# A change to a kernel

A Trainium2 kernel in raw Bass. Each change is traced through the code before it is run; then its result is given, and at the end why.

## The inputs

From the reference program:

~~~python
kernel_name = 'mk_early_fusion_d2_tok_img256_r4_02622d'
~~~

The reference program's inputs, by name, type and shape:

~~~text
x: float32 [8, 3, 64, 64]
txt: float32 [8, 77, 64]
L0_tok_ln1_g: float32 [192]
L0_tok_ln1_b: float32 [192]
L0_tok_W1: float32 [192, 64]
L0_tok_b1: float32 [64]
L0_tok_ln2_g: float32 [64]
L0_tok_ln2_b: float32 [64]
L0_tok_Wp1: float32 [64, 64]
L0_tok_bp1: float32 [64]
L0_tok_lnp_g: float32 [64]
L0_tok_lnp_b: float32 [64]
L0_tok_Wp2: float32 [64, 64]
L0_tok_bp2: float32 [64]
L0_attn_ln_g: float32 [64]
L0_attn_ln_b: float32 [64]
L0_attn_w_qkv: float32 [64, 768]
L0_attn_w_out: float32 [256, 64]
L0_attn_b_out: float32 [64]
L0_attn_res_kernel: float32 [8, 1, 33, 1]
L0_ffn_Wr: float32 [64, 8]
L0_ffn_br: float32 [8]
L0_ffn_ln_g: float32 [8, 64]
L0_ffn_ln_b: float32 [8, 64]
L0_ffn_W1: float32 [8, 64, 256]
L0_ffn_b1: float32 [8, 256]
L0_ffn_W2: float32 [8, 256, 64]
L0_ffn_b2: float32 [8, 64]
L1_attn_e: float32 [4, 512, 64]
L1_attn_p: float32 [512, 64]
L1_attn_ln_scale: float32 [64]
L1_attn_W_q: float32 [8, 64, 64]
L1_attn_W_k: float32 [8, 64, 64]
L1_attn_W_v: float32 [8, 64, 64]
L1_attn_W_o: float32 [64, 512]
L1_attn_gamma: float32 [1, 8, 1, 1]
L1_ffn_sW1: float32 [64, 64]
L1_ffn_sb1: float32 [64]
L1_ffn_sW2: float32 [64, 128]
L1_ffn_sb2: float32 [128]
L1_ffn_sW3: float32 [128, 64]
L1_ffn_sb3: float32 [64]
L1_ffn_eW1: float32 [4, 64, 128]
L1_ffn_eb1: float32 [4, 128]
L1_ffn_eW2: float32 [4, 128, 64]
L1_ffn_eb2: float32 [4, 64]
L1_ffn_eW3: float32 [4, 64, 64]
L1_ffn_eb3: float32 [4, 64]
L1_ffn_gW: float32 [64, 4]
L1_ffn_gb: float32 [4]
~~~

## The kernel

This version passes the check below. Parts that the changes do not touch are left out, as marked.

~~~python
import itertools
from contextlib import ExitStack
import numpy as np
import concourse.bass as bass
from concourse import mybir
F32 = mybir.dt.float32
F32R = mybir.dt.float32r
ALU = mybir.AluOpType
ACT = mybir.ActivationFunctionType
AX = mybir.AxisListType
B = 8
D = 64
# ... lines 13 to 23 left out
BP = B // 2
# ... lines 25 to 34 left out
NP = 270
TT = 90
# ... lines 37 to 103 left out
def program(nc, xpatch, txt, w1, ln1, vec, mat, wide, const, taps, out):
    with ExitStack() as ctx:
        def sb(name, shape, dt=F32):
            return ctx.enter_context(nc.sbuf_tensor(name, shape, dt))
        sems = {}
        def sem(name):
            if name not in sems:
                sems[name] = nc.alloc_semaphore(name=name)
            return sems[name]
# ... lines 113 to 116 left out
        PS = ctx.enter_context(nc.psum_tensor("PS", [128, 8, 512], F32))
        CO = sb("CO", [128, C_W])
# ... lines 119 to 124 left out
        ident = CO[:, C_ID:C_ID + 128]
# ... lines 126 to 141 left out
        first = ExitStack()
        def fs(name, shape, dt=F32):
            return first.enter_context(nc.sbuf_tensor(name, shape, dt))
# ... lines 145 to 150 left out
        def spin(n, bank=7, low=0):
# ... lines 152 to 159 left out
        def warm(function, n=0):
            nc.scalar.activation(WU[:, n:n + 1], CO[0:1, 0:1], function)
        S = ExitStack()
        def ts(name, shape, dt=F32):
            return S.enter_context(nc.sbuf_tensor(name, shape, dt))
# ... lines 165 to 190 left out
        with nc.Block() as block:
# ... lines 192 to 215 left out
            def _(act):
# ... lines 217 to 243 left out
                nc.scalar.copy(CB[:, 0:1], PS[:, 3, 0:1]).then_inc(sem("b1"), 1)
# ... lines 245 to 253 left out
                nc.scalar.copy(CB[:, 1:2], PS[:, 6, 0:1]).then_inc(sem("bp1"), 1)
# ... lines 255 to 307 left out
            def _(pe):
# ... lines 309 to 372 left out
                def spread(n, c, bank):
                    for g, cols in enumerate(spans):
                        last = nc.tensor.matmul(PS[:, bank, cols], AW[:, n, c, 2 * g:2 * g + 2, :].rearrange("p a d -> p (a d)"),
                                                ident[0:TA, 0:TA], start=True, stop=True)
# ... lines 377 to 388 left out
            def _(dve):
# ... lines 390 to 402 left out
                v.tensor_tensor(TC[:, :], PS[:, 2, 0:HC], TR[:, :], ALU.mult).then_inc(sem("t2_cent"), 1)
# ... lines 404 to 407 left out
                v.tensor_tensor(TN[:, :], TB[:, :], TR[:, :], ALU.mult).then_inc(sem("t2_done"), 1)
# ... lines 409 to 412 left out
                v.tensor_tensor(TN[:, :], TB[:, :], TR[:, :], ALU.mult).then_inc(sem("tp_done"), 1)
# ... lines 414 to 426 left out
                for c in range(2):
                    dve.wait_ge(sem("a_spread"), c + 1)
                    v.tensor_tensor(A2[:, c, :], AC[:, c, :], PS[:, 5 + c, 0:2 * U], ALU.mult).then_inc(sem("a_norm"), 1)
                    s = slice(2 * c, 2 * c + 2)
# ... lines 431 to 440 left out
                for c in range(2):
                    dve.wait_ge(sem("a_spread"), 3 + c)
                    v.tensor_tensor(pairwise(XL, c), AC[:, c, :], PS[:, 1 + c, 0:2 * U], ALU.mult)
        phase_over()
        S.close()
        KT = 2 * NT
        KS = BP * KT
        flat = AA[:, :, :, :].rearrange("p b h n -> p (b h n)")
        sizes = {"XM": BP * NP, "LSQ": BP * NP, "LCE": BP * NP, "LSW": KS * D, "WR": KS * E0, "RL": KS * E0, "RD": KS * E0,
                 "RT": KS * E0, "R1": KS * E0, "R2": KS * E0, "RE": KS * E0, "RM": 3 * KS, "LV": KS, "LST": 2 * KS}
        places = dict(zip(sizes, itertools.accumulate(sizes.values())))
        assert places["LST"] <= (B - 1) * H * SW
# ... lines 453 to 455 left out
        XM, LSQ, LCE = (within(n, 128, NP) for n in ("XM", "LSQ", "LCE"))
        LSW = within("LSW", TT, D)
        WR = flat[0:TT, places["WR"] - sizes["WR"]:places["WR"]]
        RL, RD, RT, R1, R2, RE = (within(n, TT, E0) for n in ("RL", "RD", "RT", "R1", "R2", "RE"))
        RM, LST = (within(n, TT, KS) for n in ("RM", "LST"))
        LV = flat[0:TT, places["LV"] - sizes["LV"]:places["LV"]]
        VARS, LOGITS = 6, 7
        def need(eng, *waits):
            for name, value in waits:
                if value > 0:
                    eng.wait_ge(sem(name), value)
        def tiles(g):
            return slice(g * TT, (g + 1) * TT)
        def centre(p, bank):
            return nc.tensor.matmul(PS[:, bank, 0:NP], CO[:, C_CEN:C_CEN + 128], HT[:, p, :], start=True, stop=True)
        def variances(p, bank, c):
            for g in range(NT):
                last = nc.tensor.matmul(PS[0:TT, bank, c + 2 * g:c + 2 * g + 2], LSQ[:, p, tiles(g)],
                                        CO[:, C_AVG:C_AVG + 2 * D:D], start=True, stop=True)
            return last
        def logits(p, weights, n, bank=LOGITS):
            for g in range(NT):
                c = (p * NT + g) * 2 * n
                last = nc.tensor.matmul(PS[0:TT, bank, c:c + 2 * n], LCE[:, p, tiles(g)], weights, start=True, stop=True)
            return last
        def spread(p, bank):
            for g in range(NT):
                k = p * KT + 2 * g
                last = nc.tensor.matmul(PS[:, bank, tiles(g)], LSW[:, k:k + 2, :].rearrange("p a d -> p (a d)"),
                                        ident[0:TT, 0:TT], start=True, stop=True)
# ... lines 486 to 488 left out
        def roots(dst, src, twice):
            return nc.scalar.activation(dst, src, ACT.Sqrt, scale=1.0 + EPS if twice else 1.0,
                                        bias=col(CO, C_EPS2 if twice else C_EPS, TT))
        def widened(p, n):
            k = slice(p * KT, (p + 1) * KT)
            return nc.scalar.copy(LSW[:, k, :], LST[:, n, k].unsqueeze(2).broadcast_to([TT, KT, D]))
        def normalised(p, bank):
            return nc.vector.tensor_tensor(XM[:, p, :], LCE[:, p, :], PS[:, bank, 0:NP], ALU.mult)
        def router_read(dve, tag, bias, n):
            L = RL[:, :, 0:n]
            nc.vector.tensor_tensor(L, PS[0:TT, LOGITS, 0:KS * n].rearrange("p (k n) -> p k n", n=n),
                                    LST[:, 0, :].unsqueeze(2).broadcast_to([TT, KS, n]), ALU.mult
                                    ).then_inc(sem(tag + "_read"), 1)
            dve.wait_ge(sem(tag + "_read"), 1)
            nc.vector.tensor_tensor(L, L, bias.unsqueeze(1).broadcast_to([TT, KS, n]), ALU.add
# ... lines 504 to 507 left out
            nc.vector.tensor_tensor(RD[:, :, 0:n], L, RM[:, 0, :].unsqueeze(2).broadcast_to([TT, KS, n]), ALU.subtract
                                    ).then_inc(sem(tag + "_sub"), 1)
        def router_dve(dve, tag, n, gates):
            v = nc.vector
            K = KS
# ... lines 513 to 517 left out
            wide = lambda x: x.unsqueeze(2).broadcast_to([TT, K, n])
            iota = CO[0:TT, C_IOTA:C_IOTA + n].unsqueeze(1).broadcast_to([TT, K, n])
            L, D_, T, O1, O2 = (x[:, :, 0:n] for x in (RL, RD, RT, R1, R2))
            top = RM[:, 0, :]
            for k, hot in enumerate((O1, O2)):
                step(v.tensor_tensor(T, L, wide(top), ALU.is_lt))
                step(v.scalar_tensor_tensor(out=T, in0=T, scalar=100.0, in1=iota, op0=ALU.mult, op1=ALU.add))
                step(v.tensor_reduce(RM[:, 1, :], T, AX.X, ALU.min))
                step(v.tensor_tensor(hot, iota, wide(RM[:, 1, :]), ALU.is_equal))
                if k == 0:
                    step(v.scalar_tensor_tensor(out=L, in0=hot, scalar=-1e30, in1=L, op0=ALU.mult, op1=ALU.add))
# ... lines 529 to 532 left out
            if gates:
                step(v.tensor_reduce(RM[:, 1, :], RE[:, :, 0:n], AX.X, ALU.add))
                step(v.reciprocal(RM[:, 2, :], RM[:, 1, :]))
                step(v.tensor_tensor(T, RE[:, :, 0:n], wide(RM[:, 2, :]), ALU.mult))
                v.tensor_tensor(D_, T, wide(RM[:, 2, :]), ALU.subtract).then_inc(sem(tag + "_gsub"), 1)
                dve.wait_ge(sem(tag + "_gexp"), 1)
            step(v.tensor_tensor(T, RE[:, :, 0:n], O1, ALU.mult))
            step(v.tensor_reduce(RM[:, 1, :], T, AX.X, ALU.add))
            step(v.reciprocal(RM[:, 2, :], RM[:, 1, :]))
            v.tensor_tensor(WR[:, 0:K * n].rearrange("p (k n) -> p k n", n=n), T, wide(RM[:, 2, :]), ALU.mult
                            ).then_inc(sem(tag + "_w"), 1)
        def ranked(dve, tag, pairs, bank, part):
            v = nc.vector
            k = slice(pairs[0] * KT, (pairs[-1] + 1) * KT)
# ... lines 547 to 554 left out
            wide = lambda x: x.unsqueeze(2).broadcast_to([TT, n, E0])
            iota = CO[0:TT, C_IOTA:C_IOTA + E0].unsqueeze(1).broadcast_to([TT, n, E0])
            L, T, O1, O2, apart = (x[:, k, :] for x in (RL, RT, R1, R2, RD))
            top, index, second = (RM[:, x, k] for x in range(3))
            def highest(hot, top):
                step(v.tensor_tensor(T, L, wide(top), ALU.is_lt))
                step(v.scalar_tensor_tensor(out=T, in0=T, scalar=100.0, in1=iota, op0=ALU.mult, op1=ALU.add))
                step(v.tensor_reduce(index, T, AX.X, ALU.min))
                step(v.tensor_tensor(hot, iota, wide(index), ALU.is_equal))
            if part == 0:
                step(v.tensor_tensor(L, PS[0:TT, bank, pairs[0] * KT * E0:(pairs[-1] + 1) * KT * E0].rearrange(
                    "p (k n) -> p k n", n=E0), wide(LST[:, 0, k]), ALU.mult))
                step(v.tensor_tensor(L, L, WI[0:TT, X_BR:X_BR + E0].unsqueeze(1).broadcast_to([TT, n, E0]), ALU.add))
                step(v.tensor_reduce(top, L, AX.X, ALU.max))
                highest(O1, top)
            else:
                step(v.scalar_tensor_tensor(out=L, in0=O1, scalar=-1e30, in1=L, op0=ALU.mult, op1=ALU.add))
                step(v.tensor_reduce(second, L, AX.X, ALU.max))
                highest(O2, second)
                step(v.tensor_tensor(apart, O1, O2, ALU.subtract))
                step(v.tensor_tensor(O1, O1, O2, ALU.add))
# ... lines 576 to 585 stand in the diff
            for p in range(BP):
                centre(p, p).then_inc(sem("h_centred"), 1)
            pe.wait_ge(sem("h_slide"), 2)
            for p in range(BP):
                pe.wait_ge(sem("h_squared"), p + 1)
                for g in range(NT):
                    k = p * KT + 2 * g
                    last = nc.tensor.matmul(PS[0:KS, VARS, 0:TT], SV[:, KS - 2 - k:2 * KS - 2 - k], LSQ[:, p, tiles(g)],
                                            start=k == 0, stop=k == KS - 2, skip_group_check=True)
            last.then_inc(sem("h_var"), 1)
            for p in range(BP):
                pe.wait_ge(sem("h_kept"), p + 1)
# ... lines 598 to 609 stand in the diff
                act.wait_ge(sem("h_centred"), p + 1)
# ... lines 611 to 634 stand in the diff
        VU = ts("VU", [128, 3, 2, H * DH])
        M3 = ts("M3", [NL, 2, 4])
        E3 = ts("E3", [NL, H, U])
        Z3 = ts("Z3", [NL, 4, H])
        P3 = ts("P3", [128, 2, H, NL])
        M1 = ts("M1", [UT, 4, 4])
        E1_ = ts("E1_", [UT, H, 2, NL])
        P1 = ts("P1", [UT, 2 * H, 128])
        Z1 = ts("Z1", [UT, 3, 2 * H])
# ... lines 644 to 671 left out
        SMALL = slice(0, DH)
# ... lines 673 to 682 left out
        with nc.Block() as block:
            @block.tensor
            def _(pe):
                def project(b):
                    if b > 1:
                        pe.wait_ge(sem("f_pt"), upto(b - 1, 2, 2))
                    elif b:
# ... lines 690 to 715 left out
                def scores3(b):
# ... lines 717 to 723 left out
                    for hh in range(2):
                        for r in range(4):
                            rows = slice(32 * r, 32 * r + 32)
# ... lines 727 to 729 left out
                def scores1(b):
# ... lines 731 to 735 left out
                    for hh in range(2):
                        for t in range(2):
                            for r in range(4):
                                rows = slice(32 * r, 32 * r + 32)
# ... lines 740 to 743 left out
                def turn3(b, t):
# ... lines 745 to 748 left out
                    for h in range(H):
                        last = nc.tensor.transpose(PS[0:UT, bank(b, 2 * t + h // 4), h % 4 * NL:(h % 4 + 1) * NL],
                                                   E3[:, h, t * UT:(t + 1) * UT], ident[0:NL, 0:NL])
# ... lines 752 to 762 left out
                def turn_weighed(b):
                    pe.wait_ge(sem("f_wx"), upto(b, 1, 1))
                    for hh in range(2):
                        last = nc.tensor.transpose(PS[0:NL, bank(b, 1), hh * 128:(hh + 1) * 128], WX[:, hh, :], ident)
                    last.then_inc(sem("f_w"), 1)
                def turn1(b):
                    pe.wait_ge(sem("f_p1"), upto(b, 1, 1))
                    pe.wait_ge(sem("f_w0"), upto(b, 1, 1))
                    for q in range(2):
                        for t in range(2):
                            for k in range(4):
                                h = 4 * q + k
                                c = h % 2 * U + t * UT
                                last = nc.tensor.transpose(PS[:, h // 2, c:c + UT], P1[:, 2 * h + t, :], ident[0:UT, 0:UT])
# ... lines 777 to 785 left out
                def ffn_bias_turned():
                    pe.wait_ge(sem("fb1_row"), 1)
                    for k in range(4):
                        last = nc.tensor.matmul(PS[:, TAIL, 4 * k:4 * k + 4], rows[:, k * 128:(k + 1) * 128], ident[:, 0:128:32],
# ... lines 790 to 822 left out
                def step(b, it, n):
                    for q in range(2):
# ... lines 825 to 827 left out
                        elif it:
# ... lines 829 to 871 left out
                FIRST = {1: lambda b: (project(b), values(b)), 3: scores3, 6: scores1, 8: lambda b: turn3(b, 0), 9: lambda b: turn3(b, 1),
# ... lines 873 to 1025 left out
            def _(act):
                def high(b):
                    if b > 2:
                        act.wait_ge(sem("f_v"), upto(b - 1, 1, 1))
                    nc.scalar.copy(XS[HALVES[b % 2], :], XAP[HALVES[b % 2], b // 2, :]).then_inc(sem("f_xh"), 1)
# ... lines 1031 to 1076 left out
                def attended(b):
# ... lines 1078 to 1080 left out
                    nc.scalar.copy(OC[:, :, :], PS[:, TAIL:TAIL + 2, 0:N]).then_inc(sem("f_oo"), 1)
# ... lines 1082 to 1089 left out
                FIRST = {1: query, 4: lambda b: (exps3(b, 0), exps3(b, 1)), 7: lambda b: exps1(b, 0), 8: lambda b: exps1(b, 1), 9: turned3, 10: weighed}
                PREPARED = {1: (9,), 4: (0, 10), 7: (1,), 8: (2,), 9: (3, 4), 10: (5,), 11: (6, 7)}
                def prepared(e):
                    if e == 0:
                        act.wait_ge(sem("fb1_mm"), 1)
                    if e == 10:
                        act.wait_ge(sem("wvo_mm"), 1)
                        nc.scalar.copy(WV[:, :], PS[:, TAIL + 1, :]).then_inc(sem("wvo"), 1)
# ... lines 1098 to 1102 left out
                def opened(b):
                    if b > 1:
                        act.wait_ge(sem("f_u"), upto(b - 2, 1, 1))
                    for q in range(2):
# ... lines 1107 to 1109 left out
                        nc.scalar.copy(ST[:, b % 2, 4 * q:4 * q + 4, SMALL], both[:, :, SMALL]).then_inc(sem("f_y0"), 1)
# ... lines 1111 to 1152 left out
                def rooted(pairs, bank):
                    k = slice(pairs[0] * KT, (pairs[-1] + 1) * KT)
                    act.wait_ge(sem("d_var"), pairs[-1] + 1)
                    for n, twice in enumerate((False, True)):
                        roots(LST[:, n, k], PS[0:TT, bank, k], twice).then_inc(sem("d_rooted"), 1)
# ... lines 1158 to 1173 left out
                def copied(p, part):
# ... lines 1175 to 1179 left out
                    if part:
                        nc.scalar.copy(dst, src).then_inc(sem("n_qk"), 1)
# ... lines 1182 to 1193 left out
                def other_half(p):
                    act.wait_ge(sem("n_sub"), p + 1)
                    nc.scalar.activation(EE[:, p % 2, :, :].rearrange("p (g r) n -> p r g n", r=4)[:, 2:4, :, :],
                                         DD[:, :, :, :], ACT.Exp).then_inc(sem("n_exp"), 1)
# ... lines 1198 to 1230 left out
            def _(pool):
# ... lines 1232 to 1276 left out
                def normalised(i):
                    p, own = i // 2, slice(i % 2 * H, (i % 2 + 1) * H)
                    pool.wait_ge(sem("n_zr"), p + 1)
                    pool.wait_ge(sem("n_e0"), p + 1)
                    nc.gpsimd.tensor_tensor(AA[0:NL, i, :, DH:LIVE], EE[:, p % 2, own, :],
                                            ZR[:, p % 2, own].unsqueeze(2).broadcast_to([NL, H, NL]),
                                            ALU.mult).then_inc(sem("n_a"), 1)
# ... lines 1284 to 1301 left out
            def _(dve):
# ... lines 1303 to 1329 left out
                def total3(b):
                    dve.wait_ge(sem("f_z3"), upto(b, 4, 1))
                    v.scalar_tensor_tensor(out=Z3[:, 2, :], in0=Z3[:, 0, :], scalar=float(COPIES - 1), in1=Z3[:, 1, :],
                                           op0=ALU.mult, op1=ALU.add).then_inc(sem("f_z3"), 1)
                    dve.wait_ge(sem("f_z3"), upto(b, 4, 2))
                    v.scalar_tensor_tensor(out=Z3[:, 3, :], in0=E3[:, :, U - 1], scalar=float(PAD - 1), in1=Z3[:, 2, :],
                                           op0=ALU.mult, op1=ALU.add).then_inc(sem("f_z3"), 1)
# ... lines 1337 to 1339 left out
                def total1(b):
                    e1 = E1_[:, :, :, :].rearrange("p h t n -> p (h t) n")
                    dve.wait_ge(sem("f_e1"), upto(b, 2, 2))
                    v.scalar_tensor_tensor(out=Z1[:, 1, :], in0=e1[:, :, 0], scalar=float(ZL - 1), in1=Z1[:, 0, :],
                                           op0=ALU.mult, op1=ALU.add).then_inc(sem("f_z1"), 1)
                def inverse1(b):
# ... lines 1346 to 1348 left out
                    if b < 2:
                        v.tensor_scalar(e1[:, :, 0], e1[:, :, 0], ROOT, None, ALU.mult).then_inc(sem("f_e10"), 1)
                def small(b):
                    dve.wait_ge(sem("f_w"), upto(b, 1, 1))
                    dve.wait_ge(sem("f_z3"), upto(b, 4, 4))
                    v.scalar_tensor_tensor(out=AA[0:NL, b, :, SMALL],
# ... lines 1355 to 1357 left out
                                           op0=ALU.mult, op1=ALU.mult).then_inc(sem("f_w0"), 1)
# ... lines 1359 to 1375 left out
                FIRST = {1: (key, value), 3: (top3,), 6: (top1, summed3, total3), 7: (inverse3,), 9: (total1, inverse1),
                         11: (small,)}
                def kept(p, bank):
                    dve.wait_ge(sem("d_squared"), p + 1)
                    v.tensor_copy(LCE[:, p, :], PS[:, bank, 0:NP]).then_inc(sem("d_kept"), 1)
# ... lines 1381 to 1383 left out
                def inverted():
                    k = slice(0, len(EARLY) * KT)
                    dve.wait_ge(sem("d_rooted"), 2)
                    v.reciprocal(LST[:, :, k], LST[:, :, k]).then_inc(sem("d_inv"), 1)
# ... lines 1388 to 1391 left out
                def rescaled():
                    for p in EARLY:
                        dve.wait_ge(sem("d_spread"), p + 1)
                        normalised(p, p).then_inc(sem("d_done"), 1)
                NORM = {2: (kept_early,), 7: (inverted,), 10: (ranked_first,),
                        11: (rescaled, lambda: ranked(dve, "d", EARLY, NORMS, 1))}
                def body(b):
                    for it in range(ITERS):
                        end = DH if it == ITERS - 1 else LIVE
                        for n in range(2):
                            for q in range(2):
                                own = slice(4 * q, 4 * q + 4)
                                if n == 0:
                                    dve.wait_ge(sem("f_m1"), upto(b, STEPS, 2 * it + q + 1))
                                    v.scalar_tensor_tensor(out=NN[:, own, 0:LIVE], in0=ST[:, b % 2, own, 0:LIVE], scalar=N_S,
                                                           in1=heads4(PS[:, PINV + q, 0:4 * SW])[:, :, 0:LIVE],
                                                           op0=ALU.mult, op1=ALU.add).then_inc(sem("f_n"), 1)
                                else:
                                    dve.wait_ge(sem("f_m2"), upto(b, STEPS, 2 * it + q + 1))
                                    dve.wait_ge(sem("f_td"), upto(b, STEPS, 2 * it + q + 1))
                                    v.scalar_tensor_tensor(out=ST[:, b % 2, own, 0:end],
                                                           in0=heads4(PS[:, PINV + q, 0:4 * SW])[:, :, 0:end],
                                                           scalar=S_M, in1=TD[:, own, 0:end],
                                                           op0=ALU.mult, op1=ALU.add).then_inc(sem("f_st"), 1)
# ... lines 1416 to 1445 left out
                def summed(i):
# ... lines 1447 to 1453 left out
                    v.scalar_tensor_tensor(out=z[:, 1, :], in0=e[:, :, 0], scalar=float(ZL - 1), in1=z[:, 0, :],
                                           op0=ALU.mult, op1=ALU.add).then_inc(sem("n_z"), 1)
                    dve.wait_ge(sem("n_z"), 3 * i + 2)
                    v.reciprocal(z[:, 2, :], z[:, 1, :]).then_inc(sem("n_z"), 1)
                    v.tensor_scalar(e[:, :, 0], e[:, :, 0], ROOT, None, ALU.mult).then_inc(sem("n_e0"), 1)
# ... lines 1459 to 1483 left out
                v.scalar_tensor_tensor(out=CX[:, 2:3], in0=CX[:, 1:2], scalar=1.0 / ROOT, in1=CX[:, 0:1],
                                       op0=ALU.mult, op1=ALU.max).then_inc(sem("n_top"), 1)
                dve.wait_ge(sem("n_top"), 3)
                v.tensor_scalar(CG[:, :], ident[0:DH, 0:DH], CX[:, 2:3], None, ALU.mult).then_inc(sem("n_diag"), 1)
# ... lines 1488 to 1493 left out
                v.tensor_scalar(RCK[:, :], RC[:, :], SIG, None, ALU.mult).then_inc(sem("n_rck"), 1)
# ... lines 1495 to 1507 left out
        S = ExitStack()
# ... lines 1509 to 1549 left out
        with nc.Block() as block:
# ... lines 1551 to 1777 left out
            def _(act):
# ... lines 1779 to 1784 left out
                def rooted(pairs):
                    need(act, ("f_lv", pairs[-1] + 1))
                    k = slice(pairs[0] * KT, (pairs[-1] + 1) * KT)
                    roots(LST[:, 0, k], LV[:, k], True).then_inc(sem("f_rooted"), 1)
# ... lines 1789 to 1802 left out
                def values(n):
                    need(act, ("d_v", n + 1), ("d_pv", UNITS * (n - 1)))
                    nc.scalar.copy(VM[:, n % 2, :, :], PS[:, MADE:MADE + 2, :]).then_inc(sem("d_vm"), 1)
                def rest(n):
                    need(act, ("d_l", n + 1), ("d_lk", n), ("d_pv", UNITS * (n - 1)))
                    nc.scalar.activation(LS[:, :], PS[:, MADE, 0:2 * D], ACT.Square).then_inc(sem("d_ls"), 1)
                    nc.scalar.copy(VR[:, n % 2, :, :], PS[:, MADE, 2 * D:4 * D].rearrange("p (t d) -> p t d", t=2)
                                   ).then_inc(sem("d_vr"), 1)
                def exps(b, m):
                    n = slot(b, m)
                    for k in range(2):
# ... lines 1814 to 1821 left out
                        nc.scalar.activation(e, e, ACT.Exp, scale=NG[:, g:g + 1]).then_inc(sem("d_e"), 1)
# ... lines 1823 to 1839 left out
                warm(ACT.Gelu)
                for s in range(STEPS):
# ... lines 1842 to 1853 left out
                    if s == LAG - 1:
                        for p in range(BP):
                            need(act, ("r_turned", p + 1), ("clear", 1))
                            nc.scalar.copy(WG[0:E0, p, :], PS[0:E0, 4 + p, 0:NP]).then_inc(sem("r_high"), 1)
# ... lines 1858 to 1866 left out
                warm(ACT.Exp)
# ... lines 1868 to 1873 left out
                warm(ACT.Sqrt)
                need(act, ("d_acc", B))
                own, other = HALVES[(B - 1) % 2], HALVES[B % 2]
                nc.scalar.copy(RU[own, :], RS[other, :]).then_inc(sem("d_turn"), 1)
            @block.vector
            def _(dve):
# ... lines 1880 to 1883 left out
                def centred(p, bank):
                    need(dve, ("f_squared", p + 1))
                    v.tensor_copy(LCE[:, p, :], PS[:, bank, 0:NP]).then_inc(sem("f_kept"), 1)
                def varied(p):
                    need(dve, ("f_var", p + 1))
                    v.tensor_copy(LV[:, p * KT:(p + 1) * KT], PS[0:TT, GATE + 1, 0:KT]).then_inc(sem("f_lv"), 1)
                def inverted(n, pairs):
                    need(dve, ("f_rooted", n))
                    k = slice(pairs[0] * KT, (pairs[-1] + 1) * KT)
                    v.reciprocal(LST[:, 0, k], LST[:, 0, k]).then_inc(sem("f_inv"), 1)
                def rescaled(p, bank):
                    need(dve, ("f_spread", p + 1), ("f_kept", p + 1))
                    normalised(p, bank).then_inc(sem("f_done"), 1)
# ... lines 1897 to 1899 left out
                def weighted(t):
                    p, q = divmod(t, PAIRS)
                    need(dve, ("m_y", t + 1), ("m_wb", t + 1), ("m_s", 3 * (p - 1) + 1 + q // 2 if p else 0))
                    v.scalar_tensor_tensor(out=YW[:, q, :, :], in0=PS[:, OUT:OUT + 2, 0:NP], scalar=WI[:, X_B2 + q:X_B2 + q + 1],
                                           in1=WB[:, t % 2, :, :], op0=ALU.add, op1=ALU.mult).then_inc(sem("m_yw"), 1)
# ... lines 1905 to 1950 left out
                last_pair = slice((BP - 1) * KT, BP * KT)
                v.reciprocal(LST[:, :, last_pair], LST[:, :, last_pair]).then_inc(sem("e_inv"), 1)
                need(dve, ("e_inv", 1), ("e_logit", 1))
                ranked(dve, "e", LATE, LOGITS, 0)
                ranked(dve, "e", LATE, LOGITS, 1)
                need(dve, ("e_spread", 1))
                normalised(BP - 1, 5).then_inc(sem("e_done"), 1)
                need(dve, ("r_tanh", 1))
                v.scalar_tensor_tensor(out=RT, in0=RD, scalar=0.5, in1=RM[:, 1, :].unsqueeze(2).broadcast_to([TT, KS, E0]),
                                       op0=ALU.mult, op1=ALU.mult).then_inc(sem("r_share"), 1)
                need(dve, ("r_share", 1))
                v.scalar_tensor_tensor(out=WR.rearrange("p (k n) -> p k n", n=E0), in0=R1, scalar=0.5, in1=RT,
                                       op0=ALU.mult, op1=ALU.add).then_inc(sem("r_w"), 1)
# ... lines 1964 to 2001 left out
            def _(pool):
                def spread_out(b):
                    i, o = divmod(b, 2)
                    need(pool, ("f_done", i + 1))
                    x = XM[HALVES[o], i, :]
                    for k, half in enumerate(HALVES):
                        nc.gpsimd.tensor_copy(XZ[k * D:k * D + D - 1, b, 0:N], x[0:D - 1, 0:N]).then_inc(sem("d_xa"), 1)
                        pool.wait_ge(sem("d_xa"), 2 * b + k + 1)
                    nc.gpsimd.tensor_copy(ZT[:, b, 32:64], XZ[:, b, 256:288]).then_inc(sem("d_x"), 1)
                    pool.wait_ge(sem("d_x"), b + 1)
# ... lines 2012 to 2039 left out
                spread_out(0)
                spread_out(1)
                for b in range(B - 1):
                    if b + 2 < B:
                        spread_out(b + 2)
# ... lines 2045 to 2048 left out
        S = ExitStack()
        H1 = ts("H1", [128, BP, E1, 2, NP])
        S1 = ts("S1", [128, BP, NP])
        S2 = ts("S2", [128, BP, 2, NP])
        H2 = ts("H2", [128, 2, 2, 2, NP])
        HF = ts("HF", [128, BP, NP])
        SV = ts("SV", [128, 2 * KS - 2])
        SR = ts("SR", [KS, KS, D])
        RQ = ts("RQ", [KS, TT])
        RR = ts("RR", [KS, TT])
        FH = ts("FH", [128, 2, NP])
        FT = ts("FT", [128, 2, NP])
        OS = ts("OS", [TT, BP, 2, NT, D])
        FIRST = ("first0", "first1", "shared1", "first2", "first3", "shared2")
        LATER = ("second0", "second1", "gate0", "gate1", "sum")
        BY_ACT = ("first0", "first2", "shared1", "second0", "second1", "flip")
        mixed = lambda a, b: [x for pair in itertools.zip_longest(a, b) for x in pair if x]
        stage = lambda names, p: [(name, p) for name in names]
        with_flip = lambda uses, p: uses[:2] + [("flip", p)] + uses[2:]
        ORDER = (stage(FIRST, 0) + stage(FIRST, 1) + [("turn", 0), ("turn", 1)]
                 + mixed(stage(FIRST, 2), stage(LATER, 0)) + with_flip(mixed(stage(FIRST, 3), stage(LATER, 1)), 0)
                 + with_flip(mixed(stage(LATER, 2), stage(LATER, 3)), 1) + [("flip", 2), ("flip", 3)])
        TURN = {use: n for n, use in enumerate(ORDER)}
        EMPTIED = {}
        for use in ORDER:
            who = "g_act" if use[0] in BY_ACT or (use[0] in FIRST and use[1] < 2) else "g_dve"
            EMPTIED[use] = (who, 1 + sum(name == who for name, _ in EMPTIED.values()))
        def filled(name, p):
            return "g_full", TURN[name, p] + 1
        def emptied(name, p):
            return EMPTIED[name, p]
        def banks(name, p):
            return 2 * (TURN[name, p] % 4)
        def put(eng, p, t, lo=0, hi=TT):
            eng.dma_start(out[2 * p:2 * p + 2, t * TT + lo:t * TT + hi, :].rearrange("b p d -> p b d"), OS[lo:hi, p, :, t, :]
                          ).then_inc(sem("g_put"), 16)
        REST = N - 2 * TT
        with nc.Block() as block:
# ... lines 2087 to 2097 left out
            @block.gpsimd
            def _(pool):
                nc.gpsimd.memset(SV[:, :], 0.0).then_inc(sem("h_slide"), 1)
                pool.wait_ge(sem("h_slide"), 1)
                nc.gpsimd.tensor_copy(SV[:, KS - 2:KS], CO[:, C_AVG:C_AVG + 2 * D:D]).then_inc(sem("h_slide"), 1)
                nc.gpsimd.tensor_copy(SR[:, :, :], ident[0:KS, 0:KS].unsqueeze(2).broadcast_to([KS, KS, D])
                                      ).then_inc(sem("h_slide"), 1)
                for p in range(BP):
                    nc.gpsimd.tensor_tensor(HF[:, p, :], HT[:, p, :], WI[:, X_SB3:X_SB3 + 1].broadcast_to([128, NP]),
                                            ALU.add).then_inc(sem("g_hf"), 1)
            @block.tensor
            def _(pe):
                def room(name, p):
                    n = TURN[name, p]
# ... lines 2112 to 2120 stand in the diff
                        need(pe, ("h_done", p + 1))
                    bank = room(f"first{e}", p)
                    for o, half in enumerate(HALVES):
                        for c in range(2):
                            w = W_E1 + e * 128 + c * D
                            last = nc.tensor.matmul(PS[c * D:(c + 1) * D, bank + o, 0:NP], MA[half, w:w + D], XM[half, p, :],
                                                    start=True, stop=True)
                    last.then_inc(sem("g_full"), 1)
                def shared1(p):
                    bank = room("shared1", p)
                    for half in HALVES:
                        last = nc.tensor.matmul(PS[half, bank, 0:NP], MA[half, W_S1:W_S1 + D], XM[half, p, :],
                                                start=True, stop=True)
                    last.then_inc(sem("g_full"), 1)
                def shared2(p):
                    need(pe, emptied("shared1", p))
                    bank = room("shared2", p)
                    for o, half in enumerate(HALVES):
                        for c in range(2):
                            w = W_S2 + c * D
                            last = nc.tensor.matmul(PS[c * D:(c + 1) * D, bank + o, 0:NP], MA[half, w:w + D], S1[half, p, :],
                                                    start=True, stop=True)
                    last.then_inc(sem("g_full"), 1)
                def part(p, q):
                    return 1 + (2 * p + q if p < 2 else 2 + 2 * q + p)
                def second(p, q, crossed):
# ... lines 2147 to 2149 left out
                    else:
                        need(pe, emptied(f"first{2 * q}", p), emptied(f"first{2 * q + 1}", p))
# ... lines 2152 to 2160 left out
                def gate(p, q):
                    need(pe, emptied("turn", p // 2))
# ... lines 2163 to 2169 left out
                def total(p):
                    need(pe, emptied("shared2", p))
# ... lines 2172 to 2188 left out
                def flip(p):
                    need(pe, emptied("sum", p))
                    bank = room("flip", p)
                    for t in range(NT):
                        last = nc.tensor.transpose(PS[0:TT, bank, t * 128:(t + 1) * 128], FT[:, p % 2, tiles(t)], ident)
                    last.then_inc(sem("g_full"), 1)
                def turn(k):
                    need(pe, ("k_w", 1))
                    bank = room("turn", k)
                    for m in range(2):
                        for o in range(2):
                            for g in range(NT):
                                c = (((2 * k + m) * NT + g) * 2 + o) * E1
                                last = nc.tensor.matmul(PS[o * D:o * D + E1, bank + m, tiles(g)], WR[:, c:c + E1],
                                                        ident[0:TT, 0:TT], start=True, stop=True, skip_group_check=True)
                    last.then_inc(sem("g_full"), 1)
                def firsts(p):
                    first(p, 0)
                    first(p, 1)
                    shared1(p)
                    first(p, 2)
                    first(p, 3)
                    shared2(p)
                def later_and_first(p, ahead):
                    second(p, 0, False)
                    first(ahead, 0)
                    second(p, 0, True)
                    if p:
                        flip(p - 1)
                    second(p, 1, False)
                    first(ahead, 1)
                    second(p, 1, True)
                    shared1(ahead)
                    gate(p, 0)
                    first(ahead, 2)
                    gate(p, 1)
                    first(ahead, 3)
# ... lines 2226 to 2238 stand in the diff
                later_and_first(0, 2)
                later_and_first(1, 3)
                for q in range(2):
                    for crossed in (False, True):
                        for p in (2, 3):
                            second(p, q, crossed)
                    if q == 0:
                        flip(1)
                for q in range(2):
# ... lines 2248 to 2254 left out
            def _(act):
                def first(p, e):
                    need(act, filled(f"first{e}", p))
                    bank = banks(f"first{e}", p)
                    nc.scalar.activation(H1[:, p, e, :, :], PS[:, bank:bank + 2, 0:NP], ACT.Relu,
                                         bias=WI[:, X_EB1 + e:X_EB1 + e + 1]).then_inc(sem("g_act"), 1)
                def shared1(p):
                    need(act, filled("shared1", p))
                    nc.scalar.activation(S1[:, p, :], PS[:, banks("shared1", p), 0:NP], ACT.Relu,
                                         bias=VE[:, V_SB1:V_SB1 + 1]).then_inc(sem("g_act"), 1)
# ... lines 2265 to 2271 left out
                def flip(p):
                    need(act, filled("flip", p))
                    nc.scalar.copy(OS[:, p, :, :, :], PS[0:TT, banks("flip", p), 0:NT * 128].rearrange(
                        "p (t b d) -> p b t d", t=NT, b=2)).then_inc(sem("g_act"), 1)
                def shared2(p):
                    need(act, filled("shared2", p))
                    bank = banks("shared2", p)
                    nc.scalar.activation(S2[:, p, :, :], PS[:, bank:bank + 2, 0:NP], ACT.Relu,
                                         bias=WI[:, X_SB2:X_SB2 + 1]).then_inc(sem("g_act"), 1)
                def later_and_first(p, ahead):
                    first(ahead, 0)
                    second(p, 0)
                    if p:
                        flip(p - 1)
                    second(p, 1)
# ... lines 2287 to 2293 stand in the diff
                need(act, ("k_sub", 1))
                nc.scalar.activation(RE[:, :, 0:E1], RD[:, :, 0:E1], ACT.Exp).then_inc(sem("k_exp"), 1)
                first(0, 2)
                first(0, 3)
                shared2(0)
                first(1, 0)
                first(1, 1)
                shared1(1)
                need(act, ("k_gsub", 1))
                nc.scalar.activation(RE[:, :, 0:E1], RD[:, :, 0:E1], ACT.Exp).then_inc(sem("k_gexp"), 1)
                first(1, 2)
                first(1, 3)
                shared2(1)
                for k in range(2):
                    need(act, filled("turn", k))
                    for m in range(2):
                        nc.scalar.copy(WG[0:E1, 2 * k + m, :], PS[0:E1, banks("turn", k) + m, 0:NP]).then_inc(sem("k_high"), 1)
# ... lines 2311 to 2323 left out
            def _(dve):
                v = nc.vector
                def first(p, e):
                    need(dve, filled(f"first{e}", p))
                    bank = banks(f"first{e}", p)
                    v.tensor_scalar(H1[:, p, e, :, :], PS[:, bank:bank + 2, 0:NP], WI[:, X_EB1 + e:X_EB1 + e + 1], 0.0,
                                    ALU.add, ALU.max).then_inc(sem("g_dve"), 1)
                def shared2(p):
                    need(dve, filled("shared2", p))
                    bank = banks("shared2", p)
                    v.tensor_scalar(S2[:, p, :, :], PS[:, bank:bank + 2, 0:NP], WI[:, X_SB2:X_SB2 + 1], 0.0,
                                    ALU.add, ALU.max).then_inc(sem("g_dve"), 1)
                def gate(p, q):
                    need(dve, filled(f"gate{q}", p), emptied(f"second{q}", p))
                    bank = banks(f"gate{q}", p)
                    v.tensor_tensor(H2[:, p % 2, q, :, :], PS[:, bank:bank + 2, 0:NP], H2[:, p % 2, q, :, :], ALU.mult
# ... lines 2340 to 2349 left out
                def turn(k):
                    bank = banks("turn", k)
# ... lines 2352 to 2355 left out
                def later_and_first(p, ahead):
                    first(ahead, 1)
                    gate(p, 0)
                    gate(p, 1)
                    first(ahead, 3)
                    total(p)
                    shared2(ahead)
                norm_dve(dve, "k", WI[0:TT, X_GB:X_GB + E1], E1)
                router_dve(dve, "k", E1, True)
                turn(0)
                turn(1)
# ... lines 2367 to 2433 left out
~~~

## The check

Each version is built for the chip and then run in the instruction-level simulator with its race detector on. The run must end, and the outputs must be finite and agree with the reference within bounds. A version can fail by a data race, a semaphore race, a deadlock, NaN or inf, wrong values, a read of memory that it has not written, or a refusal by the build. The simulator fills memory that was never written with NaN and refuses most reads of bytes that still belong to an earlier tile. The race detector takes semaphore waits and drains, with what follows from them, as order. Queue order serves between TensorE's matmuls and transposes, except in the row-tile case below; on another engine it does not order a compute instruction's write after an earlier compute instruction's read, whatever the distance. It also counts as data races, when nothing orders them, two engines on one PSUM bank and 32-partition quadrant, reads included; two matmuls from different row tiles of one tiling mode into one bank and quadrant; and two Pool instructions in which different Q7 cores both read or both write the same 16 partitions, the cores being counted from each operand's start partition. A wait on an engine's compute instruction covers its earlier compute instructions. Most reads of SBUF or PSUM bytes last written under another tensor's name are refused, padding included.

## Change 1, to the kernel above

~~~diff
--- before.py
+++ after.py
@@ -576,10 +576,13 @@
                 step(v.tensor_tensor(top, top, second, ALU.subtract), "_gap")
         FIRST_PART = 7
         EARLY, LATE = range(BP - 1), range(BP - 1, BP)
+        SPREAD = [(4, 0), (5, 0), (6, 0), (LOGITS, 128)]
+        TURNED = slice(416, 416 + KS)
         def spread_rows(p):
+            bank, c = SPREAD[p]
             for g in range(NT):
                 k = p * KT + 2 * g
-                last = nc.tensor.matmul(PS[:, 4 + p % 2, tiles(g)], SR[:, k:k + 2, :].rearrange("p a d -> p (a d)"),
+                last = nc.tensor.matmul(PS[:, bank, c + g * TT:c + (g + 1) * TT], SR[:, k:k + 2, :].rearrange("p a d -> p (a d)"),
                                         RR[0:KS, :], start=True, stop=True)
             return last
         def norm_pe(pe, weights, n):
@@ -598,12 +601,8 @@
                 logits(p, weights, n).then_inc(sem("h_logit"), 1)
             pe.wait_ge(sem("h_inv"), 1)
             pe.wait_ge(sem("h_slide"), 3)
-            spread_rows(0).then_inc(sem("h_spread"), 1)
-            nc.tensor.transpose(PS[0:TT, VARS, 128:128 + KS], RR[0:KS, :], ident[0:KS, 0:KS]).then_inc(sem("h_turned"), 1)
-            spread_rows(1).then_inc(sem("h_spread"), 1)
-        def norm_pe_last(pe):
-            for p in range(2, BP):
-                pe.wait_ge(sem("h_done"), p - 1)
+            nc.tensor.transpose(PS[0:TT, LOGITS, TURNED], RR[0:KS, :], ident[0:KS, 0:KS]).then_inc(sem("h_turned"), 1)
+            for p in range(BP):
                 spread_rows(p).then_inc(sem("h_spread"), 1)
         def norm_act(act):
             for p in range(BP):
@@ -611,24 +610,27 @@
                 squares(p, p).then_inc(sem("h_squared"), 1)
             act.wait_ge(sem("h_var"), 1)
             nc.scalar.activation(RQ[0:KS, :], PS[0:KS, VARS, 0:TT], ACT.Sqrt, bias=col(CO, C_EPS, KS)).then_inc(sem("h_rooted"), 1)
+            warm(ACT.Exp)
+            act.wait_ge(sem("h_turned"), 1)
+            nc.scalar.copy(LST[:, 0, :], PS[0:TT, LOGITS, TURNED]).then_inc(sem("h_lst"), 1)
         def norm_dve(dve, router, bias, n):
             for p in range(BP):
                 dve.wait_ge(sem("h_squared"), p + 1)
                 nc.vector.tensor_copy(LCE[:, p, :], PS[:, p, 0:NP]).then_inc(sem("h_kept"), 1)
             dve.wait_ge(sem("h_rooted"), 1)
             nc.vector.reciprocal(RR[0:KS, :], RQ[0:KS, :]).then_inc(sem("h_inv"), 1)
-            dve.wait_ge(sem("h_spread"), 1)
-            dve.wait_ge(sem("h_kept"), 1)
-            normalised(0, 4).then_inc(sem("h_done"), 1)
-            dve.wait_ge(sem("h_turned"), 1)
-            nc.vector.tensor_copy(LST[:, 0, :], PS[0:TT, VARS, 128:128 + KS]).then_inc(sem("h_lst"), 1)
+            spread_out(dve, 0)
+            spread_out(dve, 1)
             dve.wait_ge(sem("h_lst"), 1)
             dve.wait_ge(sem("h_logit"), BP)
             router_read(dve, router, bias, n)
-            for p in range(1, BP):
-                dve.wait_ge(sem("h_spread"), p + 1)
-                dve.wait_ge(sem("h_kept"), p + 1)
-                normalised(p, 4 + p % 2).then_inc(sem("h_done"), 1)
+            spread_out(dve, 2)
+            spread_out(dve, 3)
+        def spread_out(dve, p):
+            bank, c = SPREAD[p]
+            dve.wait_ge(sem("h_spread"), p + 1)
+            dve.wait_ge(sem("h_kept"), p + 1)
+            nc.vector.tensor_tensor(XM[:, p, :], LCE[:, p, :], PS[:, bank, c:c + NP], ALU.mult).then_inc(sem("h_done"), 1)
         S = ExitStack()
         QM = ts("QM", [128, 2, UL])
         KM = ts("KM", [128, 2, UL])
@@ -2112,9 +2114,9 @@
                     if n >= 4:
                         need(pe, emptied(*ORDER[n - 4]))
                     elif n == 2:
-                        need(pe, ("h_done", BP))
+                        need(pe, ("h_done", 2))
                     elif n == 3:
-                        need(pe, ("k_read", 1))
+                        need(pe, ("h_done", BP), ("k_read", 1))
                     return banks(name, p)
                 def first(p, e):
                     if e == 0:
@@ -2226,13 +2228,7 @@
                     total(p)
                     shared2(ahead)
                 norm_pe(pe, WI[:, X_GW:X_GW + 2 * E1], E1)
-                first(0, 0)
-                first(0, 1)
-                norm_pe_last(pe)
-                shared1(0)
-                first(0, 2)
-                first(0, 3)
-                shared2(0)
+                firsts(0)
                 firsts(1)
                 turn(0)
                 turn(1)
@@ -2287,7 +2283,6 @@
                     shared1(ahead)
                     first(ahead, 2)
                 norm_act(act)
-                warm(ACT.Exp)
                 first(0, 0)
                 first(0, 1)
                 shared1(0)
~~~

### Trace

**Step 1. The diff, hunk by hunk.**
- `spread_rows`: new `SPREAD = [(4, 0), (5, 0), (6, 0), (LOGITS, 128)]` and `TURNED = slice(416, 416 + KS)`. The destination goes from bank `4 + p % 2` to banks 4, 5, 6 at column 0 and bank 7 at column 128.
- `norm_pe`: the transpose moves from bank 6, columns 128:152, to bank 7, columns 416:440, ahead of all spreads. The four spreads follow in one loop. `norm_pe_last` and its `h_done` waits go.
- `norm_act`: `warm(ACT.Exp)` moves in. ACT waits `h_turned` 1 and copies bank 7 `TURNED` into `LST[:, 0, :]`, raising `h_lst`.
- `norm_dve`: DVE no longer copies LST. Pairs 0 and 1 are normalised before `router_read`, pairs 2 and 3 after it. New helper `spread_out(dve, p)`.
- `room`: n == 2 waits `h_done` 2; n == 3 waits `h_done` BP and `k_read` 1.
- PE main: `firsts(0)` replaces the interleaved list.
- ACT main: the later `warm(ACT.Exp)` goes.

**Step 2. Sizes and columns.** B = 8 gives BP = 4; NP = 270, TT = 90, NT = 3, KT = 6, KS = 24. The four expert stages first0 to first3 make E1 = 4. The last logits column is `c + 2 * n` with c = 11·8 = 88, so logits fill 0:96 of bank 7. Spread 3 fills 128 + 0 to 128 + 270 = 398. `TURNED` is 416:440. A bank holds 512 fp32 values, so nothing overlaps in bytes or leaves the bank. Bank 6 holds variances in 0:90, later spread 2 in 0:270.

**Step 3. Does spread 2 overwrite variances still being read?** ACT reads `PS[0:KS, VARS, 0:TT]` into RQ with `h_rooted`; DVE waits it, writes RR, and raises `h_inv`; PE waits `h_inv` before any spread. The ACT read is therefore ordered before the bank 6 write.

**Step 4. Do the new `start=True` writes in bank 7 damage the logits?** The Trainium skill's PSUM page says `first_mm` clears the written bits over the bank and quadrants, not the data. Each logits matmul is a complete group with `start=True, stop=True`, so nothing later accumulates there. The finished logits survive the transpose and spread 3.

**Step 5. Bank 7 by engine.** The PE sequence after its two waits is:
- `nc.tensor.transpose(PS[0:TT, LOGITS, TURNED], ...)` with `.then_inc(sem("h_turned"), 1)`;
- `spread_rows(0)` to bank 4, three matmuls, `h_spread` 1;
- `spread_rows(1)` to bank 5, `h_spread` 2;
- `spread_rows(2)` to bank 6, `h_spread` 3;
- `spread_rows(3)` to bank 7, columns 128:218, 218:308, 308:398, on all 128 partitions, `h_spread` 4.

The hunk shows this loop complete, with no wait inside it.

ACT meanwhile does `act.wait_ge(sem("h_turned"), 1)` and then `nc.scalar.copy(LST[:, 0, :], PS[0:TT, LOGITS, TURNED])`. That read takes partitions 0:90 of bank 7, hence quadrants 0, 1 and 2. Spread 3 writes the same quadrants of the same bank.

Is the ACT read ordered before spread 3? Its completion raises `h_lst`, whose waiter in these lines is DVE: `dve.wait_ge(sem("h_lst"), 1)`. PE has no `h_lst` wait, and no `h_done` wait remains between the transpose and spread 3. Is it ordered after spread 3? ACT waits only `h_turned`, which is raised before the spreads. Neither direction exists, so a PE write and an ACT read share bank and quadrants unordered.

**Step 6. Does disjointness of columns excuse it?** Columns 416:440 and 128:398 differ, but the PSUM page puts the hazard at bank × quadrant, whatever the addresses, and asks for semaphores by bank. The check counts the same. The suspicion of step 5 stands.

**Step 7. `router_read` against spread 3.** DVE does `spread_out(dve, 0)` and `spread_out(dve, 1)`, which wait `h_spread` 1 and 2, then `h_lst` and `h_logit` 4, then reads `PS[0:TT, LOGITS, 0:KS * n]`. `h_spread` 2 does not cover spread 3. The first PE wait that knows of this read is `("k_read", 1)` in `room` for n == 3, well after spread 3. This is a second unordered pair on bank 7, quadrants 0 to 2. The removed `norm_pe_last` sent late spreads to banks 4 and 5, behind `h_done`, and never to bank 7.

**Step 8. ACT read against DVE read in bank 7.** Reads by two engines count as well. ACT's copy raises `h_lst` and DVE waits it before `router_read`; this pair is ordered. The later read of spread 3 by `spread_out(dve, 3)` follows on DVE after `h_spread` 4.

**Step 9. Timing on the ACT side.** `warm(ACT.Exp)` now stands before the `h_turned` wait. The skill's ScalarE page gives about 2.66 µs for a switch of table set, so the LST copy may come late, while PE runs straight through twelve small matmuls. An overlap is plausible; in any case no edge forces a separation.

**Step 10. Banks 0 to 5 afterwards.** `first(0, 0)` waits `h_done` 1. DVE has by then finished all four `h_kept` copies, which are earlier on its queue, and the squares they waited for. Banks 0 to 3 are free. n == 2 takes banks 4 and 5 after `h_done` 2, which covers exactly spreads 0 and 1. n == 3 takes banks 6 and 7 after `h_done` 4 and `k_read` 1, covering spreads 2 and 3 and the logits; the LST read lies before `k_read` through `h_lst`. These reuses are all closed.

**Step 11. Could it hang?** All norm PE work now precedes any DVE wait. DVE needs `h_spread` up to 4, `h_lst` and `h_logit`, all from PE or ACT without a dependence on later work. ACT needs `h_turned`, then `first(0, 0)`, `first(0, 1)` and `shared1(0)`; those need `h_done` 2 from DVE. DVE raises it before `router_read`, and `k_sub` comes from `router_read`. No cycle is visible.

**Step 12. Names and operands.** `spread_out` is bound in `program` before the block calls `norm_dve`; the pool's same-named function is local to that engine's body. The new multiply has one PSUM input and one SBUF input, legal for VectorE. ACT writes fp32 LST rows 0:90, and the following DVE read waits `h_lst`. RR is written before `h_inv`.

**Step 13. Weighing.** The values would likely be right in columns, but bank 7 has two unordered cross-engine pairs: ACT's LST copy and DVE's `router_read`, each against `spread_rows(3)`. The ACT pair comes first, and it has no ordering on any schedule. The forecast is a data race by PSUM bank conflict. The remaining doubt is whether the detector's report depends on actual overlap in time.

Verdict before the run: it fails with a data race (chance of passing: 7 in 100).

### Result

The version failed with a data race.

~~~text
PsumBankConflict: PSUM bank conflict (core 0): Activation READ(PS) and the earlier PE WRITE(PS) both use PSUM bank 7, partitions 0-31, and nothing orders them: the earlier instruction is PE instruction #5487 and engine Activation is only synchronized with PE instructions through #5477.
Prior Instruction I-10057 :  PE Matmult out=[dt.float32@PS_set+3712:[[4096, 128], [1, 90]]] in=[dt.float32@RR_set:[[90, 24], [1, 90]], dt.float32@SR_set+1152:[[1536, 24], [1, 128]]] start_tensor_calc=True stop_tensor_calc=True tile_size=(32, 128) tile_position=(0, 0) 
Current Instruction I-10457 : ACT TensorCopy wait:S[h_turned]>=1 out=[dt.float32@AA_set+6216:[[8192, 90], [1, 24]]] in=[dt.float32@PS_set+4000:[[4096, 90], [1, 24]]]  update:S[h_lst]++1
~~~

## Trying a fix

Steps 5 and 7 found it. PE #5487 writes PS_set+3712, bank 7 column 128, with SR_set+1152: pair 3, g 0. ACT reads PS_set+4000, column 416, synchronized only through #5477. Spread 3 needs `k_read`, which covers both reads, `h_lst` leading into it.

~~~diff
--- before.py
+++ after.py
@@ -604,4 +604,6 @@
             nc.tensor.transpose(PS[0:TT, LOGITS, TURNED], RR[0:KS, :], ident[0:KS, 0:KS]).then_inc(sem("h_turned"), 1)
             for p in range(BP):
+                if SPREAD[p][0] == LOGITS:
+                    pe.wait_ge(sem("k_read"), 1)
                 spread_rows(p).then_inc(sem("h_spread"), 1)
         def norm_act(act):
~~~

ACT's copy raises `h_lst`, DVE waits it before `router_read`, and PE now waits `k_read` before spread 3, so both bank 7 reads come first. No cycle appears: up to `k_read`, DVE needs only spreads 0 and 1, the logits and the transpose copy, all issued earlier. Spreads 0 to 2 stay free of waits. Layout and counts are unchanged. The remaining risk is a fault in left-out lines that the first report hid. Chance of passing: 90 in 100.

The patched version passed the check.

The run confirms a version without the conflict, though the patched version was not run on a chip. The patch cures the fault with one wait that orders both reads. It gives up an overlap: spread 3, and `first(0, 0)` behind it, now wait for DVE's logits read. The forecast's "DVE needs only spreads 0 and 1, the logits and the transpose copy" is false: up to `k_read` DVE also waits `h_squared` and `h_rooted`, and both are met without `k_read`.

## Why change 1 failed

The rule is the check's and that of the Trainium skill's PSUM page: PSUM is guarded by bank and quadrant, not by address.

Before change 1 the transpose lay in bank 6 and the spreads in banks 4 and 5, so no spread entered bank 7.

A run on the chip would go wrong whenever the accesses coincide: the Trainium skill reports `PSUM_COLLISION` and wrong reads, disjoint columns included. How often they would meet is not run.

The trace in hindsight. Step 5 decided it, with step 6 closing the column excuse. Step 11 has false words: "All norm PE work now precedes any DVE wait". PE waits `h_kept` up to 4 and `h_inv` inside `norm_pe`, and DVE's waits on `h_squared` and `h_rooted` come before those. Its conclusion of no cycle does not depend on that. Step 7 is wrong that `("k_read", 1)` is the first PE wait that knows of DVE's read: `("h_done", BP)` stands before it in the same call, and DVE raises that count after `router_read`. Both waits come after spread 3, so the pair stays unordered. Step 2 took E1 = 4 from stage names, as its definition is left out. The doubt of step 13 about overlap in time is settled for the detector: the message rests on missing order. Step 7's second pair, `router_read` against spread 3, is not named by the message, and no run tested it alone; the patched version orders it by the `k_read` wait.

To carry over. When a change packs new PSUM results into columns of a bank already in use, check every access by another engine to the bank against each TensorE write there, by bank and quadrant, and find the waits that order the pair one way or the other.
